# A change to a kernel

A Trainium2 kernel in raw Bass. Each change is traced through the code before it is run; then its result is given, and at the end why.

## The inputs

From the reference program:

~~~python
kernel_name = 'mk_flamingo_gated_d1_seqx_r8_ab9dc0'
~~~

The reference program's inputs, by name, type and shape:

~~~text
x: float32 [64, 64, 128]
ctx_1024: float32 [64, 64, 128]
g_xattn: float32 [1]
g_ffn: float32 [1]
L0_xattn_Wq: float32 [128, 128]
L0_xattn_bq: float32 [128]
L0_xattn_Wk: float32 [128, 128]
L0_xattn_bk: float32 [128]
L0_xattn_Wv: float32 [128, 128]
L0_xattn_bv: float32 [128]
L0_xattn_Wo: float32 [128, 128]
L0_xattn_bo: float32 [128]
L0_ffn_sg: float32 [352, 128]
L0_ffn_su: float32 [352, 128]
L0_ffn_sd: float32 [128, 352]
L0_ffn_rg: float32 [7, 352, 128]
L0_ffn_ru: float32 [7, 352, 128]
L0_ffn_rd: float32 [7, 128, 352]
L0_ffn_wr: float32 [7, 128]
L0_ffn_rb: float32 [7]
~~~

## The kernel

This version passes the check below. Parts that the changes do not touch are left out, as marked.

~~~python
from contextlib import ExitStack
import concourse.bass as bass
from concourse import mybir
F32 = mybir.dt.float32
F32R = mybir.dt.float32r
BF16 = mybir.dt.bfloat16
ALU = mybir.AluOpType
ACT = mybir.ActivationFunctionType
AX = mybir.AxisListType
P = 128
D = 128
B, L = 64, 64
H, DK = 16, 8
U = L // 2
I = 352
E = 8
GB = 8
NG = B // GB
GT = GB * L
NT = GT // P
CH = [(0, 128), (128, 128), (256, 96)]
NC_ = len(CH)
NS = E * NC_
HS = 8
VW = DK + 1
def stages(batch_at, context_at, ahead, score_banks, context_banks):
    scores = {batch_at(b): b for b in range(GB)}
    context = {context_at(m): m for m in range(NT)}
    return {"score_banks": score_banks, "context_banks": context_banks,
            "queries": {n - ahead: b for n, b in scores.items()}, "scores": scores,
            "transposes": {n + 1: b for n, b in scores.items()}, "probs": {n + 2: b for n, b in scores.items()},
            "context": context, "normalise": {n + 1: m for n, m in context.items()},
            "project": {n + 2: m for n, m in context.items()}}
BESIDE = stages(lambda b: 8 + 3 * (b // 2) + b % 2, lambda m: 11 + 3 * m, 3, (5,), (7,))
ALONE = stages(lambda b: 8 + b, lambda m: 11 + 2 * m, 5, (5, 4), (7, 3))
DOWN_AT = {8: 0, 10: 1, 12: 2, 14: 3, **{3 * e + 4: e for e in range(4, E - 1)}}
SPREAD_AT = {n - 1: e for n, e in DOWN_AT.items()}
WEIGH_AT = {n + 1: e for n, e in DOWN_AT.items()}
PICK_AT = 2
WT_AT = 7
CHOOSE_AT = 3
KEYS_AT = {3 + j: j for j in range(4)}
VALUES_AT = 7
GUP = 8
SPLIT_AT = {8 + k: k for k in range(GUP + NC_)}
BIG = 1e30
HUGE = 1e38
EPS = 1e-5
SCALE = float(DK) ** -0.5
def gated_block(nc, x, ctxT, gates, wq, bq, wk, bk, wv, bv, wo, bo, wgu, wd, wrT, rb, out):
    st = ExitStack()
    with st:
        def sb(name, shape, dt=F32):
            return st.enter_context(nc.sbuf_tensor(name, shape, dt))
        def sem(name):
            return st.enter_context(nc.semaphore(name))
        bank = [st.enter_context(nc.psum_tensor(f"bank{i}", [P, 512], F32)) for i in range(8)]
        ident = sb("ident", [P, P])
        quadpick = sb("quadpick", [P, GB, 4, L], BF16)
        picked = sb("picked", [P, GB, 4])
        quadmask = sb("quadmask", [P, 4])
        headsum = sb("headsum", [P, GB, P])
        rowmask = sb("rowmask", [P, 4])
        halfmask = sb("halfmask", [P, 2])
        pick16 = sb("pick16", [16, E, P], F32R)
        negh = sb("negh", [P, NT])
        wq_sb, wk_sb, wv_sb, wo_sb = (sb(n, [P, D]) for n in ("wq_sb", "wk_sb", "wv_sb", "wo_sb"))
        bqk = sb("bqk", [P, 2])
        bv_b = sb("bv_b", [P, D])
        bv_rest = sb("bv_rest", [P, D])
        bv_part = sb("bv_part", [P, 3, D], BF16)
        bv_parts = sb("bv_parts", [P, D], BF16)
# ... lines 73 to 81 left out
        GUW = E * 2 * I
# ... lines 83 to 88 left out
        x2 = sb("x2", [P, NT, D])
        ctx = sb("ctx", [P, GB, 2, L])
        stats = sb("stats", [P, NT, 6])
        mv = sb("mv", [P, NT, 2])
# ... lines 93 to 100 left out
        q = sb("q", [P, GT])
        qsq = xnT
        qexp = sb("qexp", [P, GB, 4, L])
        kquad = sb("kquad", [P, 4, GT])
        top8 = sb("top8", [P, 4, 8])
        rest = sb("rest", [P, 4, L])
        keybias = sb("keybias", [P, 4, L], BF16)
        bias = sb("bias", [P, L])
        seld = sb("seld", [P, 2, L])
        selP = sb("selP", [P, NT, H])
        vblk = sb("vblk", [P, GB * 8, 2, VW])
        mx = sb("mx", [P, 2, 8])
        prob = sb("prob", [P, 2, 8, L])
# ... lines 114 to 130 left out
        W = sb("W", [P, NT, 8])
        W16 = sb("W16", [P, NT, 16])
        whi = sb("whi", [P, NT, 8], F32R)
        WT = sb("WT", [16, GT], F32R)
        work = sb("work", [P, 6144])
        wB = work[:, 0:1024].rearrange("p (s t) -> p s t", s=2)
        acc = work[:, 1024:1536]
        yw = work[:, 1536:2048]
        lgT = qexp[0:8, 0:2].rearrange("p b r l -> p (b r l)")
        fin = work[:, 2048:2560].rearrange("p (m d) -> p m d", m=NT)
# ... lines 141 to 148 left out
        c_ident = sem("c_ident")
        c_gp = sem("c_gp")
        c_masks = sem("c_masks")
        c_zero = sem("c_zero")
        c_pick = sem("c_pick")
# ... lines 154 to 160 left out
        bv_split = sem("bv_split")
        bv_ok = sem("bv_ok")
# ... lines 163 to 178 left out
        k_ok = sem("k_ok")
        qsq_ok = sem("qsq_ok")
        qexp_ok = sem("qexp_ok")
        norm_ps = sem("norm_ps")
# ... lines 183 to 233 left out
        y_ps = sem("y_ps")
        yw_ok = sem("yw_ok")
        acc_ok = sem("acc_ok")
        fT_ps = sem("fT_ps")
        keep_ok = sem("keep_ok")
# ... lines 239 to 244 left out
        def meet(eng):
            eng.drain().then_inc(arrived, 1)
            eng.wait_ge(go[eng.engine], 1)
            eng.sem_inc(go[eng.engine], -1)
        def meet_pool(gp):
            gp.drain()
            gp.wait_ge(arrived, 4)
            gp.sem_inc(arrived, -4)
            gp.sem_clear(counted)
            for sem_ in go.values():
                gp.sem_inc(sem_, 1)
        def raw_weights(k):
            w = GUW // GUP
            if k < GUP:
                return work[:, k * w:(k + 1) * w]
            c = k - GUP
            return work[0:CH[c][1], c * E * D:(c + 1) * E * D]
        def split_weights(k, gate_up, down):
            if k < GUP:
                return gate_up[:, k * GUW // GUP:(k + 1) * GUW // GUP]
            return down[0:CH[k - GUP][1], k - GUP]
        def turn(banks, k):
            return bank[banks[k % len(banks)]]
        x_v = x.rearrange("(t p) d -> p t d", p=P)
        out_v = out.rearrange("(t p) d -> p t d", p=P)
        @block.sync
        def _(sp):
            def load_x(g):
                sp.dma_start(xg[:], x_v[:, bass.ds(g * NT, NT), :]).then_inc(x_in, 16)
            def load_ctx(g):
                src = ctxT[:, bass.ds(g * GT, GT)].rearrange("p (b l) -> p b l", b=GB)
                for twice in range(2):
                    sp.dma_start(ctx[:, :, twice], src).then_inc(ctx_in, 16)
            def next_group(g):
                sp.wait_ge(xn_ok, 1)
                sp.wait_ge(xpb_ok, 1)
                load_x(g)
                sp.wait_ge(k_ps, 1)
                sp.wait_ge(v_ps, 2)
                load_ctx(g)
            def store(g):
                sp.wait_ge(fin_ok, 1)
                sp.dma_start(out_v[:, bass.ds(g * NT, NT), :], fin).then_inc(out_done, 16)
            def landed():
                sp.wait_ge(x_in, 16)
                sp.wait_ge(ctx_in, 32)
            load_x(0)
            for dst, src in ((wq_sb, wq), (wk_sb, wk), (wv_sb, wv), (wo_sb, wo)):
                sp.dma_start(dst[:], src).then_inc(wqkv_in, 16)
            load_ctx(0)
            for dst, src in ((bqk[:, 0:1], bq.unsqueeze(1)), (bqk[:, 1:2], bk.unsqueeze(1)),
                             (wr_sb[:, 0:7], wrT),
                             (bv_b[:], bv.unsqueeze(0).broadcast_to([P, D])),
                             (bo_b[:], bo.unsqueeze(0).broadcast_to([P, D])),
                             (rb_b[:, 0:7], rb.unsqueeze(0).broadcast_to([P, 7])),
                             (gate_in[:], gates.unsqueeze(0).broadcast_to([P, 2]))):
                sp.dma_start(dst, src).then_inc(small_in, 16)
            for k in range(GUP):
                sp.dma_start(raw_weights(k), wgu[:, k * GUW // GUP:(k + 1) * GUW // GUP]).then_inc(gu_in[k], 16)
            next_group(1)
            for c, (c0, w) in enumerate(CH):
                sp.wait_ge(wgt_lo, -(-(c + 1) * E * D // (GUW // GUP)))
                sp.dma_start(raw_weights(GUP + c).rearrange("p (e h) -> p e h", e=E),
                             wd[:, c0:c0 + w, :].rearrange("e i h -> i e h")).then_inc(wd_in[c], 16)
            sp.wait_ge(x_in, 32)
            sp.wait_ge(ctx_in, 64)
            meet(sp)
            next_group(2)
            landed()
            meet(sp)
            with sp.Fori(2, NG - 1) as g:
                store(g - 2)
                next_group(g + 1)
                landed()
                sp.wait_ge(out_done, 16)
                meet(sp)
            store(NG - 3)
            sp.wait_ge(out_done, 16)
            meet(sp)
            store(NG - 2)
            sp.wait_ge(fin_ok, 2)
            sp.dma_start(out_v[:, (NG - 1) * NT:NG * NT, :], fin).then_inc(out_done, 16)
            sp.wait_ge(out_done, 32)
        @block.gpsimd
        def _(gp):
            gp.memset(ident[:], 0.0).then_inc(c_gp, 1)
            gp.memset(negh[:], -0.5).then_inc(c_gp, 1)
            gp.memset(wr_sb[:, 7:8], 0.0).then_inc(c_gp, 1)
            gp.wait_ge(c_gp, 3)
            gp.affine_select(out=ident[:], in_=ident[:], compare_op=ALU.not_equal, fill=1.0, base=0,
                             pattern=[[-1, P]], channel_multiplier=1).then_inc(c_ident, 1)
            def masks():
                gp.memset(headsum[:], 1.0).then_inc(c_gp, 1)
                gp.memset(pick16f, 0.0).then_inc(c_gp, 1)
                gp.memset(rb_b[:, 7:8], -BIG).then_inc(c_gp, 1)
                gp.memset(ltwo[:], -3 * HUGE).then_inc(c_gp, 1)
                gp.wait_ge(c_gp, 7)
                gp.affine_select(out=headsum[:], in_=headsum[:], compare_op=ALU.is_ge, fill=0.0, base=0,
                                 pattern=[[P, GB], [-DK, P]], channel_multiplier=1).then_inc(c_gp, 1)
                gp.wait_ge(c_gp, 8)
                gp.affine_select(out=headsum[:], in_=headsum[:], compare_op=ALU.is_ge, fill=0.0, base=DK - 1,
                                 pattern=[[-P, GB], [DK, P]], channel_multiplier=-1).then_inc(c_masks, 1)
                gp.affine_select(out=pick16f, in_=pick16f, compare_op=ALU.not_equal, fill=1.0, base=0,
                                 pattern=[[-1, E], [0, P]], channel_multiplier=1).then_inc(c_gp, 1)
                gp.wait_ge(c_gp, 9)
                gp.affine_select(out=pick16f, in_=pick16f, compare_op=ALU.not_equal, fill=1.0, base=-E,
                                 pattern=[[-1, E], [0, P]], channel_multiplier=1).then_inc(c_pick, 1)
            def expand_queries(b):
                gp.tensor_tensor(
                    qexp[:, b], q[:, b * L:(b + 1) * L].unsqueeze(1).broadcast_to([P, 4, L]),
                    rowmask[:].unsqueeze(2).broadcast_to([P, 4, L]), ALU.mult).then_inc(qexp_ok, 1)
            def attend(n, at):
                if n == 0:
                    gp.wait_ge(var_ok, 1)
                    gp.tensor_tensor(rstd[:], ve[:], negh[:], ALU.pow).then_inc(rstd_ok, 1)
                if n == 1:
                    gp.wait_ge(tbo_ok, 1)
                    gp.tensor_tensor(xpb[:], xg[:], tbo[:].unsqueeze(1).broadcast_to([P, NT, D]),
                                     ALU.add).then_inc(xpb_ok, 1)
                if n == 2:
                    gp.wait_ge(q_ok, 1)
                    gp.wait_ge(rowmask_ok, 1)
                if n in at["queries"]:
                    expand_queries(at["queries"][n])
                if n == 22:
                    gp.wait_ge(var2_ok, 1)
                    gp.tensor_tensor(rstd2[:], ve2[:], negh[:], ALU.pow).then_inc(rstd2_ok, 1)
            def weights_lo(k):
                gp.wait_ge(wgt_hi, k + 1)
                gp.tensor_tensor(split_weights(k, gu_lo, wd_lo), raw_weights(k),
                                 split_weights(k, gu_hi, wd_hi).bitcast(F32), ALU.subtract).then_inc(wgt_lo, 1)
            def lo_part(n):
                w = CH[n % 3][1]
                gp.wait_ge(hi_ok, n + 1)
                gp.tensor_tensor(h_lo[0:w, n % HS], hg[0:w, n % 2], h_hi[0:w, n % HS].bitcast(F32),
                                 ALU.subtract).then_inc(lo_ok, 1)
            def add_expert(e):
                gp.wait_ge(yw_ok, e + 1)
                if e == 0:
                    gp.tensor_copy(acc, yw).then_inc(acc_ok, 1)
                else:
                    gp.wait_ge(acc_ok, e)
                    gp.tensor_tensor(acc, acc, yw, ALU.add).then_inc(acc_ok, 1)
            def iteration(experts, attention, finishing=False):
                at = BESIDE if experts else ALONE
                for n in range(NS):
                    if finishing and n == 0:
                        gp.tensor_tensor(acc, acc, yw, ALU.add).then_inc(last_ok, 1)
                    if attention and n == 0:
                        attend(0, at)
                    if experts and n >= 1:
                        lo_part(n - 1)
                    if experts and n in WEIGH_AT:
                        add_expert(WEIGH_AT[n])
                    if attention and n > 0:
                        attend(n, at)
                    if not experts and n in SPLIT_AT:
                        weights_lo(SPLIT_AT[n])
            masks()
            iteration(False, True)
            meet_pool(gp)
            iteration(True, True)
            meet_pool(gp)
            with gp.Fori(2, NG):
                iteration(True, True, True)
                meet_pool(gp)
            iteration(True, False, True)
            add_expert(E - 1)
        @block.scalar
        def _(act):
            act.wait_ge(small_in, 16 * 7)
            act.activation(tgate[:], gate_in[:], ACT.Tanh).then_inc(tgate_ok, 1)
            def weights_hi(k):
                act.wait_ge(gu_in[k] if k < GUP else wd_in[k - GUP], 16)
                act.copy(split_weights(k, gu_hi, wd_hi), raw_weights(k)).then_inc(wgt_hi, 1)
            def spread_values(hv):
                act.wait_ge(v_ps, hv + 1)
                v = bank[7][:].rearrange("p (b d) -> p b d", b=4)
                for px in range(2):
                    src = v.rearrange("p b (j x c d) -> p (b j) x c d", j=4, x=2, c=2)[:, :, px]
                    dst = vblk[:, hv * 32:hv * 32 + 32, px, 0:DK].rearrange("p (n c) d -> p n c d", c=2)
                    act.activation(dst, src, ACT.Copy, scale=halfmask[:, px:px + 1]).then_inc(vblk_ok, 1)
            def probT_copy(b):
                act.wait_ge(pT_ps, b + 1)
                if b >= 2:
                    act.wait_ge(pv_ps, b - 1)
                act.copy(probT[:, b % 2], bank[6][:]).then_inc(pT_ok, 1)
            def ctx_copy(m, banks):
                act.wait_ge(cT_ps, m + 1)
                if m >= 2:
                    act.wait_ge(o_ps, m - 1)
                act.copy(cnT[:, m % 2], turn(banks, m)[:, 0:D]).then_inc(cT_ok, 1)
            def round_h(n):
                w = CH[n % 3][1]
                act.wait_ge(h_ok, n + 1)
                if n >= HS:
                    act.wait_ge(y_ps, (n - HS) // 3 + 1)
                act.copy(h_hi[0:w, n % HS], hg[0:w, n % 2]).then_inc(hi_ok, 1)
            def gate_tanh(n):
                w = CH[n % 3][1]
                act.wait_ge(g_ps, n + 1)
                if n >= 2:
                    act.wait_ge(a_ok, n - 1)
                act.activation(tg[0:w, n % 2], bank[n % 2][0:w, :], ACT.Tanh, scale=0.5).then_inc(t_ok, 1)
            def weight_copy(e):
                act.wait_ge(wB_ps, e + 1)
                act.copy(wB[:, e % 2], bank[4][:]).then_inc(wB_ok, 1)
            def attend(n, at):
                if n == 1:
                    act.wait_ge(xnT_ps, 1)
                    act.copy(xnT[:], bank[5][:]).then_inc(xnT_ok, 1)
                if n == 2:
                    act.wait_ge(q_ps, 1)
                    act.activation(q[:], bank[6][:], ACT.Identity, bias=bqk[:, 0:1]).then_inc(q_ok, 1)
                    act.activation(qsq[:], bank[6][:], ACT.Square, bias=bqk[:, 0:1]).then_inc(qsq_ok, 1)
                if n in KEYS_AT:
                    act.wait_ge(k_ps, 1)
                    act.wait_ge(c_zero, 1)
                    r = slice(32 * KEYS_AT[n], 32 * KEYS_AT[n] + 32)
                    act.activation(kquad[r, KEYS_AT[n]], bank[7][r, :], ACT.Identity,
                                   bias=bqk[r, 1:2]).then_inc(k_ok, 1)
                if n == VALUES_AT + 1:
                    spread_values(0)
                if n == VALUES_AT + 3:
                    spread_values(1)
            def exponentials(b):
                act.wait_ge(sub_ok, b + 1)
                act.activation(prob[:, b % 2], prob[:, b % 2], ACT.Exp, scale=SCALE).then_inc(exp_ok, 1)
            def iteration(experts, attention, finishing=False):
                at = BESIDE if experts else ALONE
                for n in range(NS):
                    if experts and n == 7:
                        if finishing:
                            act.wait_ge(fin_ok, 1)
                        act.copy(x2keep, x2[:]).then_inc(keep_ok, 1)
                    if attention and n in at["probs"]:
                        probT_copy(at["probs"][n])
                    if attention and n in at["project"]:
                        ctx_copy(at["project"][n], at["context_banks"])
                    if experts:
                        if n in DOWN_AT:
                            weight_copy(DOWN_AT[n])
                        gate_tanh(n)
                    if attention and n in at["transposes"]:
                        exponentials(at["transposes"][n])
                    if experts:
                        if n == 0:
                            act.wait_ge(lgT_ps, 1)
                            act.copy(lgT, bank[6][0:8, :]).then_inc(lgT_ok, 1)
                        if n >= 1:
                            round_h(n - 1)
                        if n == WT_AT:
                            act.wait_ge(wT_ps, 1)
                            act.copy(WT[:], bank[4][0:16, :]).then_inc(wT_ok, 1)
                        if n == PICK_AT + 1:
                            act.wait_ge(dif_ok, 1)
                            act.activation(ldif[:], ldif[:], ACT.Exp).then_inc(exps_ok, 1)
                    if attention:
                        attend(n, at)
                    if not experts and n in SPLIT_AT:
                        weights_hi(SPLIT_AT[n])
                if experts:
                    weight_copy(E - 1)
                    round_h(NS - 1)
                if attention:
                    act.wait_ge(xn2T_ps, 1)
                    if experts:
                        act.wait_ge(u_ps, NS)
                    act.copy(xhi[:], bank[6][:]).then_inc(xhi_ok, 1)
# ... lines 514 to 517 left out
            with act.Fori(2, NG):
                iteration(True, True, True)
                meet(act)
            iteration(True, False, True)
        @block.vector
        def _(dve):
            dve.memset(kquad[:], 0.0).then_inc(c_zero, 1)
            dve.memset(vblk[:], 0.0).then_inc(c_zero, 1)
            dve.memset(W[:], 0.5).then_inc(c_zero, 1)
            dve.memset(halfmask[:], 0.0).then_inc(c_zero, 1)
            dve.memset(bv_parts[:], 0.0).then_inc(c_zero, 1)
            dve.memset(ones[:], 1.0).then_inc(c_zero, 1)
            dve.wait_ge(c_zero, 6)
            dve.memset(halfmask[0:64, 0:1], 1.0).then_inc(c_zero, 1)
            dve.memset(halfmask[64:128, 1:2], 1.0).then_inc(c_zero, 1)
            dve.memset(vblk[0:64, :, 0, DK:VW], 1.0).then_inc(c_zero, 1)
            dve.memset(vblk[64:128, :, 1, DK:VW], 1.0).then_inc(c_zero, 1)
            def masks():
                dve.wait_ge(c_ident, 1)
                dve.tensor_reduce(picked[:], ident[:].rearrange("p (b j r) -> p b r j", b=GB, j=4), AX.X,
                                  ALU.add).then_inc(c_zero, 1)
                dve.tensor_reduce(quadmask[:], ident[:].rearrange("p (b j r) -> p j b r", b=GB, j=4), AX.XY,
                                  ALU.add).then_inc(c_zero, 1)
                dve.wait_ge(c_zero, 12)
                dve.tensor_copy(quadpick[:], picked[:].unsqueeze(3).broadcast_to([P, GB, 4, L])).then_inc(c_zero, 1)
                dve.wait_ge(c_masks, 1)
                dve.tensor_reduce(rowmask[:], headsum[:, 0, 0:H].rearrange("p (j r) -> p r j", r=4), AX.X,
                                  ALU.add).then_inc(rowmask_ok, 1)
                dve.wait_ge(c_pick, 1)
                dve.tensor_copy(pick16[:], pick16f).then_inc(pick_ok, 1)
            def first_stats():
                for m in range(NT):
                    i = dve.bn_stats(stats[:, m], xg[:, m])
                i.then_inc(bn_ok, 1)
                dve.wait_ge(bn_ok, 1)
                for m in range(NT):
                    i = dve.bn_aggr(mv[:, m], stats[:, m])
                i.then_inc(mv_ok, 1)
                dve.wait_ge(mv_ok, 1)
                dve.tensor_scalar(ve[:], mv[:, :, 1], EPS, None, ALU.add).then_inc(var_ok, 1)
            def first_norm():
                dve.wait_ge(rstd_ok, 1)
                for m in range(NT):
                    i = dve.tensor_scalar(xn[:, m], xg[:, m], mv[:, m, 0:1], rstd[:, m:m + 1],
                                          ALU.subtract, ALU.mult)
                i.then_inc(xn_ok, 1)
            def once():
                dve.wait_ge(small_in, 16 * 7)
                dve.wait_ge(tgate_ok, 1)
                dve.tensor_scalar(tbo[:], bo_b[:], tgate[:, 0:1], None, ALU.mult).then_inc(tbo_ok, 1)
                dve.wait_ge(c_gp, 3)
                dve.tensor_copy(wr_hi[:], wr_sb[:]).then_inc(wr_ok, 1)
                dve.wait_ge(wr_ok, 1)
                dve.tensor_tensor(wr_lo[:], wr_sb[:], wr_hi[:].bitcast(F32), ALU.subtract).then_inc(wr_ok, 1)
            def split_bias():
                rest = bv_b
                for k in range(3):
                    row = slice(32 * k, 32 * k + 1)
                    dve.tensor_copy(bv_part[:, k], rest[:]).then_inc(bv_split, 1)
                    dve.wait_ge(bv_split, 2 * k + 1)
                    dve.tensor_copy(bv_parts[row], bv_part[row, k]).then_inc(bv_ok, 1)
                    if k < 2:
                        dve.tensor_tensor(bv_rest[:], rest[:], bv_part[:, k], ALU.subtract).then_inc(bv_split, 1)
                        dve.wait_ge(bv_split, 2 * k + 2)
                    rest = bv_rest
            def choose(half):
                if half == 0:
                    dve.wait_ge(norm_ps, 1)
                for r in (2 * half, 2 * half + 1):
                    src = rest[:, r - 1] if r else bank[5][:, 0:L]
                    dve.max(top8[:, r], src).then_inc(top_ok, 1)
                    dve.wait_ge(top_ok, 2 * r + 1)
                    dve.match_replace(rest[:, r], top8[:, r], src, -1.0).then_inc(top_ok, 1)
                    dve.wait_ge(top_ok, 2 * r + 2)
            def chosen():
                src = rest[:, 3]
                dve.tensor_scalar(bias[:], src, 0.0, -BIG, ALU.is_ge, ALU.mult).then_inc(bias_ok, 1)
                dve.tensor_scalar(seld[:], src.unsqueeze(1).broadcast_to([P, 2, L]), 0.0, None,
                                  ALU.is_lt).then_inc(seld_ok, 1)
                dve.wait_ge(bias_ok, 1)
                dve.tensor_tensor(keybias[:], bias[:].unsqueeze(1).broadcast_to([P, 4, L]),
                                  quadmask[:].unsqueeze(2).broadcast_to([P, 4, L]), ALU.mult).then_inc(mask_ok, 1)
            def query_mask():
                dve.wait_ge(selT_ps, 1)
                sT = bank[6][:, 0:P].rearrange("p (m x h) -> p m x h", m=NT, x=2)
                dve.tensor_copy(selP[0:64], sT[0:64, :, 0]).then_inc(selP_ok, 1)
                dve.tensor_copy(selP[64:128], sT[64:128, :, 1]).then_inc(selP_ok, 1)
            def normalise(m, banks):
                dve.wait_ge(pv_ps, 2 * m + 2)
                c = turn(banks, m)[:, 0:H * VW].rearrange("p (n v) -> p n v", v=VW)
                dve.reciprocal(rec[:, m % 2], c[:, :, DK]).then_inc(rec_ok, 1)
                dve.wait_ge(rec_ok, m + 1)
                dve.wait_ge(selP_ok, 2)
# ... lines 611 to 615 left out
                if m >= 2:
                    dve.wait_ge(cT_ps, m - 1)
                dve.tensor_tensor(cn[:, m % 2].rearrange("p (n d) -> p n d", d=DK), c[:, :, 0:DK],
                                  recs[:, m % 2].unsqueeze(2).broadcast_to([P, H, DK]),
                                  ALU.mult).then_inc(cn_ok, 1)
            def residual(m, keeping, banks):
                dve.wait_ge(o_ps, m + 1)
                dve.wait_ge(xpb_ok, 1)
                if keeping and m == 0:
                    dve.wait_ge(keep_ok, 1)
                dve.scalar_tensor_tensor(x2[:, m], turn(banks, m)[:, 0:D], tgate[:, 0:1], xpb[:, m],
                                         ALU.mult, ALU.add).then_inc(x2_ok, 1)
                dve.wait_ge(x2_ok, m + 1)
                dve.bn_stats(stats2[:, m], x2[:, m]).then_inc(bn2_ok, 1)
                dve.wait_ge(bn2_ok, m + 1)
                dve.bn_aggr(mv2[:, m], stats2[:, m]).then_inc(mv2_ok, 1)
            def softmax_shift(b, banks):
                sc = turn(banks, b)[:].rearrange("p (n k) -> p n k", n=8)
                dve.wait_ge(s_ps, b + 1)
                dve.tensor_reduce(mx[:, b % 2], sc, AX.X, ALU.max).then_inc(mx_ok, 1)
                dve.wait_ge(mx_ok, b + 1)
                if b >= 2:
                    dve.wait_ge(pT_ps, b - 1)
                dve.tensor_tensor(prob[:, b % 2], sc, mx[:, b % 2].unsqueeze(2).broadcast_to([P, 8, L]),
                                  ALU.subtract).then_inc(sub_ok, 1)
            def second_var():
                dve.wait_ge(mv2_ok, NT)
                dve.tensor_scalar(ve2[:], mv2[:, :, 1], EPS, None, ALU.add).then_inc(var2_ok, 1)
            def second_norm():
                dve.wait_ge(rstd2_ok, 1)
                for m in range(NT):
                    i = dve.tensor_scalar(xn2[:, m], x2[:, m], mv2[:, m, 0:1], rstd2[:, m:m + 1],
                                          ALU.subtract, ALU.mult)
                i.then_inc(xn2_ok, 1)
            def take_logits():
                dve.wait_ge(lg_ps, 1)
                dve.tensor_tensor(lg[:], bank[6][:, 0:NT * 8].rearrange("p (m e) -> p m e", e=8),
                                  rb_b[:].unsqueeze(1).broadcast_to([P, NT, 8]), ALU.add).then_inc(lg_ok, 1)
            def pick_experts():
                dve.wait_ge(lg_ok, 1)
# ... lines 656 to 666 left out
            def expert_weights():
                dve.wait_ge(rt_ok, 3)
                dve.wait_ge(exps_ok, 1)
                dve.scalar_tensor_tensor(lpick[:], lmark[:], HUGE, ldif[:], ALU.is_ge, ALU.mult).then_inc(w_ok, 1)
                dve.wait_ge(w_ok, 1)
                dve.tensor_reduce(lsum[:], lpick[:], AX.X, ALU.add).then_inc(w_ok, 1)
                dve.wait_ge(w_ok, 2)
                dve.reciprocal(lrec[:], lsum[:]).then_inc(w_ok, 1)
# ... lines 675 to 683 left out
            def weigh(e):
                dve.wait_ge(y_ps, e + 1)
                dve.wait_ge(wB_ok, e + 1)
                if e >= 1:
                    dve.wait_ge(acc_ok, e)
                dve.tensor_tensor(yw, bank[4][:], wB[:, e % 2], ALU.mult).then_inc(yw_ok, 1)
            def hidden(n):
                w = CH[n % 3][1]
                dve.wait_ge(t_ok, n + 1)
                dve.scalar_tensor_tensor(ag[0:w, n % 2], tg[0:w, n % 2], 1.0, bank[n % 2][0:w, :],
                                         ALU.add, ALU.mult).then_inc(a_ok, 1)
                dve.wait_ge(a_ok, n + 1)
                dve.wait_ge(u_ps, n + 1)
                if n >= 2:
                    dve.wait_ge(lo_ok, n - 1)
                dve.tensor_tensor(hg[0:w, n % 2], ag[0:w, n % 2], bank[2 + n % 2][0:w, :],
                                  ALU.mult).then_inc(h_ok, 1)
            def finish(k):
                dve.wait_ge(fT_ps, k)
                if k > 1:
                    dve.wait_ge(keep_ok, 1)
                    dve.wait_ge(out_done, 16)
                dve.scalar_tensor_tensor(fin, bank[4][:].rearrange("p (m d) -> p m d", m=NT), tgate[:, 1:2],
                                         x2keep, ALU.mult, ALU.add).then_inc(fin_ok, 1)
            def attend(n, at):
                if n == CHOOSE_AT:
                    choose(0)
                if n == CHOOSE_AT + 1:
                    choose(1)
                if n == CHOOSE_AT + 2:
                    chosen()
                if n == CHOOSE_AT + 3:
                    query_mask()
                if n in at["project"]:
                    residual(at["project"][n], at is BESIDE, at["context_banks"])
                if n in at["scores"]:
                    softmax_shift(at["scores"][n], at["score_banks"])
                if n == 22:
                    second_var()
            def iteration(experts, attention, finishing):
                at = BESIDE if experts else ALONE
                for n in range(NS):
                    if attention and n == 0:
                        first_stats()
                    if attention and n in at["normalise"]:
                        normalise(at["normalise"][n], at["context_banks"])
                    if experts:
                        if n in WEIGH_AT and n < NS - 1:
                            weigh(WEIGH_AT[n])
                        hidden(n)
                        if n + 1 in WEIGH_AT and n + 1 == NS - 1:
                            weigh(WEIGH_AT[n + 1])
                        if attention and n == NS - 1:
                            second_norm()
                        if n == 1:
                            take_logits()
                        if n == 2 and finishing:
                            finish(1)
                        if n == PICK_AT:
                            pick_experts()
                        if n == WT_AT - 1:
                            expert_weights()
                    elif n == NS - 1:
                        second_norm()
                    if attention and n == 0:
                        first_norm()
                    if attention:
                        if not experts and n == 1:
                            once()
                            masks()
                            split_bias()
                        attend(n, at)
                if experts:
                    dve.wait_ge(hi_ok, NS)
                    w = CH[-1][1]
                    dve.tensor_tensor(h_lo[0:w, (NS - 1) % HS], hg[0:w, (NS - 1) % 2],
                                      h_hi[0:w, (NS - 1) % HS].bitcast(F32), ALU.subtract).then_inc(lo_last, 1)
                if attention:
                    dve.wait_ge(xhi_ok, 1)
                    dve.tensor_tensor(xlo[:], bank[6][:], xhi[:].bitcast(F32), ALU.subtract)
                if experts:
                    weigh(E - 1)
            dve.wait_ge(x_in, 16)
            iteration(False, True, False)
            meet(dve)
            iteration(True, True, False)
            meet(dve)
            with dve.Fori(2, NG):
                iteration(True, True, True)
                meet(dve)
            iteration(True, False, True)
            finish(2)
        @block.tensor
        def _(pe):
            def values(hv):
                if hv:
                    pe.wait_ge(vblk_ok, 2)
                else:
                    pe.wait_ge(k_ok, 4)
                for b in range(4):
                    pe.matmul(bank[7][:, b * D:(b + 1) * D], ones[:], bv_parts[:], start=True, stop=False)
                    i = pe.matmul(bank[7][:, b * D:(b + 1) * D],
                                  ctx[:, hv * 4 + b].rearrange("p a l -> p (a l)"), wv_sb[:],
                                  start=False, stop=True)
                i.then_inc(v_ps, 1)
            def scores(b, banks):
                pe.wait_ge(qexp_ok, b + 1)
                if b == 0:
                    pe.wait_ge(mask_ok, 1)
                if b >= len(banks):
                    pe.wait_ge(sub_ok, b - len(banks) + 1)
                for pp in range(2):
                    dst = turn(banks, b)[:].rearrange("p (j x k) -> p j x k", j=4, x=2)[:, :, pp]
                    pair = slice(2 * pp, 2 * pp + 2)
                    pe.matmul(dst, qexp[:, b, pair], kquad[:, :, b * L:(b + 1) * L],
                              start=True, stop=False)
                    i = pe.matmul(dst, quadpick[:, b, pair].rearrange("p a l -> p (a l)"),
                                  keybias[:], start=False, stop=True)
                i.then_inc(s_ps, 1)
            def prob_transposes(b):
                pe.wait_ge(exp_ok, b + 1)
                if b == 0:
                    pe.wait_ge(selP_ok, 2)
                else:
                    pe.wait_ge(pT_ok, b)
                for j in range(4):
                    i = pe.transpose(bank[6][:, j * P:(j + 1) * P],
                                     prob[:, b % 2, 2 * j:2 * j + 2].rearrange("p a k -> p (a k)"), ident[:])
                i.then_inc(pT_ps, 1)
            def context(b, banks):
                pe.wait_ge(pT_ok, b + 1)
                pe.wait_ge(vblk_ok, 2 * (b // 4) + 2)
                if b == 0:
                    pe.wait_ge(vblk_ok, 4)
                elif b % 2 == 0 and b // 2 >= len(banks):
                    pe.wait_ge(x2_ok, b // 2 - len(banks) + 1)
                r = slice(64 * (b % 2), 64 * (b % 2) + 64)
                for n in range(8):
                    i = pe.matmul(turn(banks, b // 2)[r, n * 2 * VW:(n + 1) * 2 * VW], probT[:, b % 2, n * 64:(n + 1) * 64],
                                  vblk[:, b * 8 + n].rearrange("p x v -> p (x v)"), start=True, stop=True)
                i.then_inc(pv_ps, 1)
            def ctx_transpose(m, banks):
                pe.wait_ge(cn_ok, m + 1)
                pe.transpose(turn(banks, m)[:, 0:D], cn[:, m % 2], ident[:]).then_inc(cT_ps, 1)
            def project(m, banks):
                pe.wait_ge(cT_ok, m + 1)
                pe.matmul(turn(banks, m)[:, 0:D], cnT[:, m % 2], wo_sb[:], start=True, stop=True).then_inc(o_ps, 1)
            def second_transposes():
                pe.wait_ge(xn2_ok, 1)
                pe.wait_ge(pT_ok, GB)
                for m in range(NT):
                    i = pe.transpose(bank[6][:, m * P:(m + 1) * P], xn2[:, m], ident[:])
                i.then_inc(xn2T_ps, 1)
            def logits():
                for k, (w, xx) in enumerate(((wr_hi, xhi), (wr_hi, xlo), (wr_lo, xhi))):
                    i = pe.matmul(bank[6][0:8, :], w[:], xx[:], start=k == 0, stop=k == 2)
                i.then_inc(lgT_ps, 1)
            def logit_transposes():
                pe.wait_ge(lgT_ok, 1)
                for m in range(NT):
                    i = pe.transpose(bank[6][:, m * 8:(m + 1) * 8], lgT[:, m * P:(m + 1) * P], ident[0:8, 0:8])
                i.then_inc(lg_ps, 1)
            def weight_transposes():
                pe.wait_ge(var_w, 1)
                for m in range(NT):
                    i = pe.transpose(bank[4][0:16, m * P:(m + 1) * P], W16[:, m], ident[:])
                i.then_inc(wT_ps, 1)
            def spread_weight(e):
                if e == 0:
                    pe.wait_ge(wT_ok, 1)
                else:
                    pe.wait_ge(yw_ok, e)
                pe.matmul(bank[4][:], pick16[:, e], WT[:], start=True, stop=True).then_inc(wB_ps, 1)
            def gate_up(n, between=None):
                e, c = n // 3, n % 3
                c0, w = CH[c]
                if n >= 2:
                    pe.wait_ge(h_ok, n - 1)
                for part, (bk_, sem_) in enumerate(((n % 2, g_ps), (2 + n % 2, u_ps))):
                    o = (e * 2 + part) * I + c0
                    for k, (wt, xx) in enumerate(((gu_hi, xhi), (gu_hi, xlo), (gu_lo, xhi))):
                        i = pe.matmul(bank[bk_][0:w, :], wt[:, o:o + w], xx[:], start=k == 0, stop=k == 2)
                    i.then_inc(sem_, 1)
                    if between is not None and part == 0:
                        between()
            def down(e, between=None):
                pe.wait_ge(wB_ok, e + 1)
                for c in range(3):
                    if between is not None and c == 1:
                        between()
                    if 3 * e + c < NS - 1:
# ... lines 875 to 877 left out
                    w = CH[c][1]
                    sl = (3 * e + c) % HS
                    for k, (wt, hh) in enumerate(((wd_hi, h_hi), (wd_hi, h_lo), (wd_lo, h_hi))):
                        i = pe.matmul(bank[4][:], wt[0:w, c, e * D:(e + 1) * D], hh[0:w, sl],
                                      start=c == 0 and k == 0, stop=c == 2 and k == 2)
                i.then_inc(y_ps, 1)
            def sum_transposes(k):
                if k > 1:
                    pe.wait_ge(acc_ok, E)
                for m in range(NT):
                    i = pe.transpose(bank[4][:, m * P:(m + 1) * P], acc[:, m * P:(m + 1) * P], ident[:])
                i.then_inc(fT_ps, 1)
            def attend(n, at):
                if n == 1:
                    pe.wait_ge(xn_ok, 1)
                    for m in range(NT):
                        i = pe.transpose(bank[5][:, m * P:(m + 1) * P], xn[:, m], ident[:])
                    i.then_inc(xnT_ps, 1)
                    pe.matmul(bank[7][:], wk_sb[:], ctx[:, :, 0], start=True, stop=True).then_inc(k_ps, 1)
                if n == 2:
                    pe.wait_ge(xnT_ok, 1)
                    pe.matmul(bank[6][:], wq_sb[:], xnT[:], start=True, stop=True).then_inc(q_ps, 1)
                if n == 3:
                    pe.wait_ge(qsq_ok, 1)
                    for b in range(GB):
                        i = pe.matmul(bank[5][:, 0:L], headsum[:, b], qsq[:, b * L:(b + 1) * L],
                                      start=b == 0, stop=b == GB - 1)
                    i.then_inc(norm_ps, 1)
                if n == VALUES_AT:
                    values(0)
                if n == CHOOSE_AT + 3:
                    pe.wait_ge(seld_ok, 1)
                    pe.transpose(bank[6][:, 0:P], seld[:].rearrange("p a l -> p (a l)"),
                                 ident[:]).then_inc(selT_ps, 1)
                if n == VALUES_AT + 2:
                    values(1)
                if n in at["scores"]:
                    scores(at["scores"][n], at["score_banks"])
                if n in at["normalise"]:
                    ctx_transpose(at["normalise"][n], at["context_banks"])
                if n in at["project"]:
                    project(at["project"][n], at["context_banks"])
                if n in at["context"]:
                    for b in range(2 * at["context"][n], 2 * at["context"][n] + 2):
                        context(b, at["context_banks"])
                if n in at["transposes"]:
                    prob_transposes(at["transposes"][n])
            def iteration(experts, attention, finishing):
                at = BESIDE if experts else ALONE
                for n in range(NS):
                    if experts:
                        gate_up(n, (lambda: spread_weight(E - 1)) if n == NS - 1 else None)
                        if n == 0:
                            logits()
                        if n == 1:
                            logit_transposes()
                            if finishing:
                                pe.wait_ge(last_ok, 1)
                                sum_transposes(1)
                        if n == WT_AT:
                            if finishing:
                                pe.wait_ge(fin_ok, 1)
                            weight_transposes()
                        if n in DOWN_AT:
                            down(DOWN_AT[n])
                    if attention:
                        if experts and n == 2:
                            pe.wait_ge(lg_ok, 1)
                        if not experts:
                            if n == 3:
                                pe.wait_ge(c_masks, 1)
                            if n == 5:
                                pe.wait_ge(bv_ok, 3)
                            if n == 8:
                                pe.wait_ge(c_zero, 13)
                        attend(n, at)
                    if experts and n in SPREAD_AT:
                        spread_weight(SPREAD_AT[n])
                if experts:
                    down(E - 1, second_transposes if attention else None)
                elif attention:
                    second_transposes()
            pe.wait_ge(c_ident, 1)
            pe.wait_ge(wqkv_in, 64)
            pe.wait_ge(ctx_in, 32)
            iteration(False, True, False)
            meet(pe)
            pe.wait_ge(wr_ok, 2)
            pe.wait_ge(pick_ok, 1)
            pe.wait_ge(wgt_lo, GUP + NC_)
            iteration(True, True, False)
            meet(pe)
            with pe.Fori(2, NG):
                iteration(True, True, True)
                meet(pe)
            iteration(True, False, True)
            pe.wait_ge(yw_ok, E)
            sum_transposes(2)
def kernel(**inputs):
    import numpy as np
# ... lines 978 to 980 left out
    a = {k: np.asarray(v) for k, v in inputs.items()}
    heads = np.arange(D).reshape(4, 2, 2, DK).transpose(0, 2, 1, 3).reshape(-1)
    gate = np.concatenate([a["L0_ffn_sg"][None], a["L0_ffn_rg"]])
    up = np.concatenate([a["L0_ffn_su"][None], a["L0_ffn_ru"]])
# ... lines 985 to 997 left out
    args = [nc.dram_tensor(f"in_{k}", v.shape, _mybir.dt.from_np(v.dtype), kind="ExternalInput").ap()
            for k, v in arrays.items()]
    y = nc.dram_tensor("out_y", (B * L, D), _mybir.dt.float32, kind="ExternalOutput").ap()
    gated_block(nc, *args, y)
    r = run(nc, [{f"in_{k}": v for k, v in arrays.items()}], core_ids=[0])
    return r.results[0]["out_y"].reshape(B, L, D)
~~~

## The check

Each version is built for the chip and then run in the instruction-level simulator with its race detector on. The run must end, and the outputs must be finite and agree with the reference within bounds. A version can fail by a data race, a semaphore race, a deadlock, NaN or inf, wrong values, a read of memory that it has not written, or a refusal by the build. The simulator fills memory that was never written with NaN and refuses most reads of bytes that still belong to an earlier tile.

## Change 1, to the kernel above

~~~diff
--- before.py
+++ after.py
@@ -23,24 +23,26 @@
 NS = E * NC_
 HS = 8
 VW = DK + 1
-def stages(batch_at, context_at, ahead, score_banks, context_banks):
+def stages(batch_at, context_at, ahead, keys, values_at, score_banks, context_banks):
     scores = {batch_at(b): b for b in range(GB)}
     context = {context_at(m): m for m in range(NT)}
-    return {"score_banks": score_banks, "context_banks": context_banks,
+    return {"keys": keys, "values": {values_at: 0, values_at + 2: 1},
+            "spread": {values_at + 1: 0, values_at + 3: 1},
+            "score_banks": score_banks, "context_banks": context_banks,
             "queries": {n - ahead: b for n, b in scores.items()}, "scores": scores,
             "transposes": {n + 1: b for n, b in scores.items()}, "probs": {n + 2: b for n, b in scores.items()},
             "context": context, "normalise": {n + 1: m for n, m in context.items()},
             "project": {n + 2: m for n, m in context.items()}}
-BESIDE = stages(lambda b: 8 + 3 * (b // 2) + b % 2, lambda m: 11 + 3 * m, 3, (5,), (7,))
-ALONE = stages(lambda b: 8 + b, lambda m: 11 + 2 * m, 5, (5, 4), (7, 3))
+BESIDE = stages(lambda b: 8 + 3 * (b // 2) + b % 2, lambda m: 11 + 3 * m, 3, {3 + j: (j,) for j in range(4)}, 7,
+                (5,), (7,))
+ALONE = stages(lambda b: 8 + b, lambda m: 11 + 2 * m, 5, {3: range(4)}, 4,
+               (5, 4), (7, 3))
 DOWN_AT = {8: 0, 10: 1, 12: 2, 14: 3, **{3 * e + 4: e for e in range(4, E - 1)}}
 SPREAD_AT = {n - 1: e for n, e in DOWN_AT.items()}
 WEIGH_AT = {n + 1: e for n, e in DOWN_AT.items()}
 PICK_AT = 2
 WT_AT = 7
 CHOOSE_AT = 3
-KEYS_AT = {3 + j: j for j in range(4)}
-VALUES_AT = 7
 GUP = 8
 SPLIT_AT = {8 + k: k for k in range(GUP + NC_)}
 BIG = 1e30
@@ -333,17 +335,19 @@
             gp.wait_ge(c_gp, 3)
             gp.affine_select(out=ident[:], in_=ident[:], compare_op=ALU.not_equal, fill=1.0, base=0,
                              pattern=[[-1, P]], channel_multiplier=1).then_inc(c_ident, 1)
-            def masks():
+            def sum_mask():
                 gp.memset(headsum[:], 1.0).then_inc(c_gp, 1)
+                gp.wait_ge(c_gp, 4)
+                gp.affine_select(out=headsum[:], in_=headsum[:], compare_op=ALU.is_ge, fill=0.0, base=0,
+                                 pattern=[[P, GB], [-DK, P]], channel_multiplier=1).then_inc(c_gp, 1)
+                gp.wait_ge(c_gp, 5)
+                gp.affine_select(out=headsum[:], in_=headsum[:], compare_op=ALU.is_ge, fill=0.0, base=DK - 1,
+                                 pattern=[[-P, GB], [DK, P]], channel_multiplier=-1).then_inc(c_masks, 1)
+            def router_masks():
                 gp.memset(pick16f, 0.0).then_inc(c_gp, 1)
                 gp.memset(rb_b[:, 7:8], -BIG).then_inc(c_gp, 1)
                 gp.memset(ltwo[:], -3 * HUGE).then_inc(c_gp, 1)
-                gp.wait_ge(c_gp, 7)
-                gp.affine_select(out=headsum[:], in_=headsum[:], compare_op=ALU.is_ge, fill=0.0, base=0,
-                                 pattern=[[P, GB], [-DK, P]], channel_multiplier=1).then_inc(c_gp, 1)
                 gp.wait_ge(c_gp, 8)
-                gp.affine_select(out=headsum[:], in_=headsum[:], compare_op=ALU.is_ge, fill=0.0, base=DK - 1,
-                                 pattern=[[-P, GB], [DK, P]], channel_multiplier=-1).then_inc(c_masks, 1)
                 gp.affine_select(out=pick16f, in_=pick16f, compare_op=ALU.not_equal, fill=1.0, base=0,
                                  pattern=[[-1, E], [0, P]], channel_multiplier=1).then_inc(c_gp, 1)
                 gp.wait_ge(c_gp, 9)
@@ -392,6 +396,8 @@
                         gp.tensor_tensor(acc, acc, yw, ALU.add).then_inc(last_ok, 1)
                     if attention and n == 0:
                         attend(0, at)
+                        if not experts:
+                            router_masks()
                     if experts and n >= 1:
                         lo_part(n - 1)
                     if experts and n in WEIGH_AT:
@@ -400,7 +406,7 @@
                         attend(n, at)
                     if not experts and n in SPLIT_AT:
                         weights_lo(SPLIT_AT[n])
-            masks()
+            sum_mask()
             iteration(False, True)
             meet_pool(gp)
             iteration(True, True)
@@ -409,7 +415,6 @@
                 iteration(True, True, True)
                 meet_pool(gp)
             iteration(True, False, True)
-            add_expert(E - 1)
         @block.scalar
         def _(act):
             act.wait_ge(small_in, 16 * 7)
@@ -455,18 +460,16 @@
                     act.copy(xnT[:], bank[5][:]).then_inc(xnT_ok, 1)
                 if n == 2:
                     act.wait_ge(q_ps, 1)
+                    act.activation(qsq[:], bank[6][:], ACT.Square, bias=bqk[:, 0:1]).then_inc(qsq_ok, 1)
                     act.activation(q[:], bank[6][:], ACT.Identity, bias=bqk[:, 0:1]).then_inc(q_ok, 1)
-                    act.activation(qsq[:], bank[6][:], ACT.Square, bias=bqk[:, 0:1]).then_inc(qsq_ok, 1)
-                if n in KEYS_AT:
+                for j in at["keys"].get(n, ()):
                     act.wait_ge(k_ps, 1)
                     act.wait_ge(c_zero, 1)
-                    r = slice(32 * KEYS_AT[n], 32 * KEYS_AT[n] + 32)
-                    act.activation(kquad[r, KEYS_AT[n]], bank[7][r, :], ACT.Identity,
+                    r = slice(32 * j, 32 * j + 32)
+                    act.activation(kquad[r, j], bank[7][r, :], ACT.Identity,
                                    bias=bqk[r, 1:2]).then_inc(k_ok, 1)
-                if n == VALUES_AT + 1:
-                    spread_values(0)
-                if n == VALUES_AT + 3:
-                    spread_values(1)
+                if n in at["spread"]:
+                    spread_values(at["spread"][n])
             def exponentials(b):
                 act.wait_ge(sub_ok, b + 1)
                 act.activation(prob[:, b % 2], prob[:, b % 2], ACT.Exp, scale=SCALE).then_inc(exp_ok, 1)
@@ -543,6 +546,7 @@
                 dve.wait_ge(c_masks, 1)
                 dve.tensor_reduce(rowmask[:], headsum[:, 0, 0:H].rearrange("p (j r) -> p r j", r=4), AX.X,
                                   ALU.add).then_inc(rowmask_ok, 1)
+            def router_pick():
                 dve.wait_ge(c_pick, 1)
                 dve.tensor_copy(pick16[:], pick16f).then_inc(pick_ok, 1)
             def first_stats():
@@ -752,6 +756,7 @@
                             once()
                             masks()
                             split_bias()
+                            router_pick()
                         attend(n, at)
                 if experts:
                     dve.wait_ge(hi_ok, NS)
@@ -772,6 +777,9 @@
                 iteration(True, True, True)
                 meet(dve)
             iteration(True, False, True)
+            dve.wait_ge(acc_ok, E - 1)
+            dve.wait_ge(yw_ok, E)
+            dve.tensor_tensor(acc, acc, yw, ALU.add).then_inc(acc_ok, 1)
             finish(2)
         @block.tensor
         def _(pe):
@@ -903,14 +911,12 @@
                         i = pe.matmul(bank[5][:, 0:L], headsum[:, b], qsq[:, b * L:(b + 1) * L],
                                       start=b == 0, stop=b == GB - 1)
                     i.then_inc(norm_ps, 1)
-                if n == VALUES_AT:
-                    values(0)
+                if n in at["values"]:
+                    values(at["values"][n])
                 if n == CHOOSE_AT + 3:
                     pe.wait_ge(seld_ok, 1)
                     pe.transpose(bank[6][:, 0:P], seld[:].rearrange("p a l -> p (a l)"),
                                  ident[:]).then_inc(selT_ps, 1)
-                if n == VALUES_AT + 2:
-                    values(1)
                 if n in at["scores"]:
                     scores(at["scores"][n], at["score_banks"])
                 if n in at["normalise"]:
~~~

### Trace

1. The hunks in order.
- `stages` gains `keys` and `values_at`. ALONE has keys `{3: range(4)}` and values at 4 and 6, with spreads at 5 and 7. BESIDE keeps keys 3..6, values 7 and 9, spreads 8 and 10.
- Pool: `masks` splits into `sum_mask` (headsum, c_gp, c_masks) and `router_masks` (pick16f, rb_b, ltwo, c_gp, c_pick). The second now runs after `attend(0)` of the first iteration.
- Pool's closing `add_expert(E - 1)` goes; DVE does that add into `acc` before `finish(2)`.
- ACT: qsq is now issued before q (both read bank 6); keys and spreads come from the table.
- DVE: `router_pick` leaves `masks` and runs after `split_bias`.
- PE: `values` is issued from the table (bank 7, ones, bv_parts, ctx, wv_sb).

2. c_gp counts. The opening three memsets give 3. `sum_mask`: the memset gives 4, wait 4, the first select gives 5, wait 5, the second select raises c_masks. `router_masks`: three memsets give 6, 7, 8, wait 8, the select gives 9, wait 9, the last select raises c_pick. Each wait needs every increment issued so far, so no other subset can meet it. DVE's `wait_ge(c_gp, 3)` in `once` comes before use of wr_sb, and the first three increments are all forced before the fourth by Pool's own wait at 3. This closes.

3. Does the delay of `router_masks` block anything? Pool's `attend(0)` waits var_ok, raised by DVE's `first_stats` at n=0, which needs only x_in. Then `router_masks` runs, and c_pick frees DVE's `router_pick` at n=1. Pool needs tbo_ok at its n=1, raised in `once`, before `router_pick`. There is no cycle. The storage behind pick16f and ltwo is left out and cannot be judged.

4. The swap of qsq and q. `qsq = xnT`, and q_ps says that the matmul reading xnT has finished, so the early overwrite is safe. PE's n=3 wait on qsq_ok used to cover q's read of bank 6 as well; now q comes after it. The next bank 6 write is the selT transpose at n=6. In ALONE, `values(0)` at n=4 first waits `k_ok, 4`, on ACT instructions issued after q. The Trainium skill calls ACT's queue strict FIFO. In BESIDE, `gate_up(6)` waits h_ok 5, which needs `hidden(4)`, which needs t_ok 5 from `gate_tanh(4)`, issued after q at ACT n=2. Pool itself waits q_ok before reading q. Both phases are held by later ACT completions.

5. The values path in ALONE. PE n=1 writes bank 7 with k. ACT n=3 performs four key copies, one per 32-row quadrant, k_ok reaching 4. PE n=4 `values(0)` waits 4, so those reads of bank 7 are over. It raises v_ps to 1; ACT n=5 `spread_values(0)` raises vblk_ok to 2; PE n=6 `values(1)` waits 2; ACT n=7 raises it to 4. `context` at n=11 waits 4. SP's `v_ps, 2` is met sooner than before. Bank 7 and the counts close, and no wait is circular.

6. What else does `values(0)` read? Its first matmul is `pe.matmul(bank[7][...], ones[:], bv_parts[:], start=True, stop=False)`. bv_parts is zeroed by DVE's opening memset, then rows 0, 32 and 64 are written in `split_bias` by `dve.tensor_copy(bv_parts[row], bv_part[row, k]).then_inc(bv_ok, 1)`, so bv_ok reaches 3 when all are in place. PE's only wait on it is in `iteration`: `if n == 5: pe.wait_ge(bv_ok, 3)`. That line is unchanged. With values at 7 it stood two trips ahead of the read; with `values_at` 4 the read is issued at n=4, one trip before the wait.

7. Could some other wait before PE n=4 carry that order? List them:
- c_ident, wqkv_in, ctx_in: Pool and DMA.
- xn_ok: DVE's `first_norm` at n=0, which precedes `split_bias` at DVE n=1.
- xnT_ok, qsq_ok: ACT after PE's own transposes and matmul.
- c_masks at n=3: Pool's headsum select.
- k_ok 4: ACT after k_ps, c_zero 1, small_in.

None follows `split_bias`. DVE's `choose(0)` at n=3 does follow it, but PE first depends on it through seld_ok at n=6. So the three row copies and the PE read of bv_parts are unordered. On DVE, `split_bias` stands behind `once` and `masks` (with quadpick's wide copy), so PE can get there first and take zero or partial rows.

8. Are the zero fill and ones ordered? Their memsets precede `first_norm` on DVE, behind the `wait_ge(c_zero, 6)`, and PE waits xn_ok at n=1. So the bytes are written, and no NaN read results; the conflict is only with the later row writes. vblk and halfmask for `spread_values(0)`: the six base memsets are likewise behind xn_ok, and the four ones-fills precede `first_norm` in DVE program order, so these carry through v_ps.

9. `values(1)` at n=6 stands after the n=5 wait, so only batches 0 to 3 of group 0 are exposed. In BESIDE bv_parts is long complete.

10. The tail add on DVE. Iteration ends with `weigh(E - 1)`, raising yw_ok to 8. DVE waits acc_ok 7 and yw_ok 8, adds, raises acc_ok to 8. PE's `sum_transposes(2)` waits acc_ok E = 8, then fT_ps frees `finish(2)`. Pool's earlier adds stop at acc_ok 7: WEIGH_AT covers experts 0 to 6. The operands are SBUF views in `work` with equal start quadrant. This closes.

11. `router_pick` moved later: PE's `pick_ok, 1` wait after the first meeting still covers pick16.

12. Ranking: the one fault is the PE read of bv_parts at ALONE n=4 against DVE's `split_bias` writes, unordered on every schedule. Wrong v values for four batches could follow, but the race detector should report the unordered pair first. Forecast: a data race in the first iteration.

Verdict before the run: it fails with a data race (chance of passing: 4 in 100).

### Result

The version failed with a data race.

~~~text
RaceCondition: Single-core race (core 0)
READ(bv_parts) without proper synchronization with prior op WRITE(bv_parts) which is DVE instruction #32, but this READ is only synchronized with DVE instructions through #23.
Prior Instruction I-1265 : DVE TensorCopy wait:S[bv_split]>=1 out=[dt.bfloat16@bv_parts_set:[[128, 1], [1, 128]]] in=[dt.bfloat16@bv_part_set:[[384, 1], [1, 128]]]  update:S[bv_ok]++1
Current Instruction I-2362 :  PE Matmult wait:S[k_ok]>=4 out=[dt.float32@bank7_set:[[512, 128], [1, 128]]] in=[dt.bfloat16@bv_parts_set:[[128, 128], [1, 128]], dt.bfloat16@ones_set:[[128, 128], [1, 128]]] start_tensor_calc=True stop_tensor_calc=False tile_size=(128, 128) tile_position=(0, 0) 
~~~

## Trying a fix

Steps 6 and 7 found this fault: DVE #32, the first of the three `bv_parts` row copies, waits `bv_split` 1, while the PE Matmult into `bank7` has only `k_ok` 4 and DVE through #23. Tying the `bv_ok` wait to `at["values"]` supplies the order.

~~~diff
--- before.py
+++ after.py
@@ -953,5 +953,5 @@
                             if n == 3:
                                 pe.wait_ge(c_masks, 1)
-                            if n == 5:
+                            if n in at["values"]:
                                 pe.wait_ge(bv_ok, 3)
                             if n == 8:
~~~

PE now waits for all three row copies before `values(0)` at n=4; the repeat at n=6 is already met. DVE reaches `split_bias` at n=1 without needing PE beyond what PE issues earlier, so no cycle appears. No count changes. What remains is a second fault hidden by the first, chiefly left-out storage such as `pick16f`, now written later, or the DVE closing add; the printed waits cover the latter. Chance of passing: 88 in 100.

The patched version passed the check.

The run confirms that the wait placed before both ALONE `values` calls removes the race and closes no cycle; the patched version was not run on a chip. It cures the fault: the `bv_ok` increments belong to the row copies. The repeat at n == 6 adds no order. No part of the change is lost. The literal guards at n == 3 and n == 8 still precede PE's first reads of `headsum` and `quadpick`, and the passing run reports no fault that would call for another mend.

## Why change 1 failed

A cross-engine read needs a wait that stands before it and can be met only after the writes it reads; a later wait on the right semaphore orders nothing for it. The rule comes from the code and the message; the Trainium skill adds that engines run in parallel and synchronize only through semaphores. Before the change, the literal guard protected the read because it came first, and the `seld_ok` wait at n == 6, raised by a DVE instruction that follows `split_bias`, also stood ahead of `values(0)` at n == 7; the move to n == 4 passed both. On a chip PE could read zero or partial bias rows, giving wrong values for the first four batches; not run.

The trace in hindsight. The forecast was right: a data race, in the first iteration. Steps 6 and 7 decided it and hold. Recounted, `c_gp` runs 3, 4, 5, 8, 9, and in the last iteration `acc_ok` reaches 7 from Pool and 8 from DVE. The message bears out step 8 in that the conflict is a read against later row writes, with no unwritten memory reported. The patched version keeps the split masks, the swapped `qsq` and `q`, the early keys and values and the DVE tail add, so its passing run bears out in the simulator the orders that steps 2 to 5 and 10 found closed. Step 3 left the storage of `pick16f` and `ltwo` open because those lines are not printed; the passing run shows no fault there.

To carry over. When a change moves a call to an earlier trip of an unrolled schedule, look for waits pinned to a literal trip number elsewhere, and check that each still precedes the first read it guards.
